# A change to a kernel

A Trainium2 kernel in raw Bass. Each change is traced through the code before it is run; then its result is given, and at the end why.

## The inputs

From the reference program:

~~~python
kernel_name = 'mk_xattn_ffn_d2_seqx_r4_3a98b7'
~~~

The reference program's inputs, by name, type and shape:

~~~text
x: float32 [4, 512, 512]
ctx_2048: float32 [4, 512, 512]
mask_BxS2_bk0: bool [4, 512]
L0_ffn_gate_w: float32 [1408, 512]
L0_ffn_up_w: float32 [1408, 512]
L0_ffn_down_w: float32 [512, 1408]
L0_ffn_gate_s: float32 [1408]
L0_ffn_up_s: float32 [1408]
L0_ffn_down_s: float32 [512]
L1_ffn_w_gate: float32 [2048, 512]
L1_ffn_w_up: float32 [2048, 512]
L1_ffn_w_down: float32 [512, 2048]
~~~

## The kernel

This version passes the check below. Parts that the changes do not touch are left out, as marked.

~~~python
import concourse.bass as bass
from concourse import mybir
from contextlib import ExitStack
T, D, B, S2 = 2048, 512, 4, 512
I0, I1 = 1408, 2048
P = 128
NT = T // P
TPB = NT // B
KD = D // P
C0, C1 = I0 // P, I1 // P
PAIRS = NT // 2
FP8_MAX, ACT_FLOOR, W_FLOOR = 448.0, 1e-4, 1e-6
Q_EPS, LN_EPS = 1e-5, 1e-5
HALF_OFFSET = 1536.0
ROUND_HALF = 2.0 ** 23 + 0x6600
ROUND_WHOLE = 2.0 ** 23 + 0x6600
# ... lines 17 to 22 left out
def fused_blocks(nc, x, ctx_t, ctx_n, mask, gate_t, up_t, down_t, gate_s, up_s, down_s,
                 wg_t, wu_t, wd_t, had512, had128, eye, half, out):
    fp32, bf16, fp16 = mybir.dt.float32, mybir.dt.bfloat16, mybir.dt.float16
# ... lines 26 to 28 left out
    AX = mybir.AxisListType
    RMAX, RADD = bass.bass_isa.ReduceOp.max, bass.bass_isa.ReduceOp.add
    with ExitStack() as ctx:
        def sb(name, shape, dt=fp32):
            return ctx.enter_context(nc.sbuf_tensor(name, shape, dt))
        def sem(name):
            return ctx.enter_context(nc.semaphore(name))
        X = sb("X", [P, NT, D])
        H512 = sb("H512", [P, KD, D], fp16)
# ... lines 38 to 47 stand in the diff
        ds_bc = sb("ds_bc", [P, D])
        one_bf = sb("one_bf", [1, P], bf16)
        ones = sb("ones", [16, P])
        one_f = ones[0:1, :]
        mbias = sb("mbias", [1, B * S2], bf16)
        vrow = sb("vrow", [1, B])
        valid = sb("valid", [P, B])
# ... lines 55 to 60 left out
        cmx = sb("cmx", [P, B, 16])
        cmx_top = sb("cmx_top", [16, B])
        cmx_diag = sb("cmx_diag", [16, B, 16])
        cinv = sb("cinv", [P, B, 16])
        csd = sb("csd", [P, B, 16])
        KB = 256
        arena = sb("arena", [P, 161 * KB])
        def cut(kb, words, dt=fp32):
            a = arena[:, int(kb * KB):int(kb * KB) + words]
            return a if dt == fp32 else a.bitcast(dt)
# ... lines 71 to 75 left out
        ctxT = cut(96, 4096).rearrange("p (e k m) -> p e k m", e=2, k=KD)
        wdq = cut(112, 4096).rearrange("p (e k m) -> p e k m", e=2, k=KD)
        a_xn = [cut(128 + 2 * u, 512) for u in range(2)]
        a_v = [cut(132 + 2 * u, 512) for u in range(2)]
        a_pow = cut(136, 512)
# ... lines 81 to 86 stand in the diff
        hh = cut(34, 2816, fp16).rearrange("p (c m) -> p c m", c=C0)
# ... lines 88 to 94 stand in the diff
        b_mark = [cut(16 + 4 * u, 1024, bf16) for u in range(2)]
        w1raw = [cut(24, 2048), cut(84, 2048)]
        Wg = cut(34, 4096, bf16).rearrange("p (k i) -> p k i", k=KD)
# ... lines 98 to 100 left out
        ctxs = cut(96, 16384).rearrange("p (e t k m) -> p e t k m", e=B, t=2, k=KD)
# ... lines 102 to 125 left out
        a_sm = sb("a_sm", [P, 2, 3, KD])
# ... lines 127 to 129 left out
        ps = ctx.enter_context(nc.psum_tensor("ps", [P, 8, 512], fp32))
        def bank(i):
            return ps[:, i, :]
        def bank4(i):
            return ps[:, i, :].rearrange("p (k m) -> p k m", k=4)
# ... lines 135 to 144 left out
        prep, ones_r, mask_r, wdq_r, eye16 = (
            sem(n) for n in ("prep", "ones_ready", "mask_ready", "wdq_ready", "eye16"))
        ds_ps, ds_r, valid_ps, valid_r = sem("ds_ps"), sem("ds_ready"), sem("valid_ps"), sem("valid_ready")
        c_amax0, c_amax, c_turned, c_top, c_all, c_small, c_scaled, c_grid = (
            sem("c_" + n) for n in ("amax0", "amax", "max_turned", "max_top", "all", "small", "scaled", "grid"))
        st_step, st_rstd = {}, {}
        for g in "abcd":
            st_step[g], st_rstd[g] = sem(g + "_stat"), sem(g + "_rstd")
        a_xn_r, a_smalls, a_v_r, a_round, a_xdq_r, a_tp, a_xT_r, a_mm, a_add = (
            sem("a_" + n) for n in ("xn_ready", "smalls", "v_ready", "rounding", "xdq_ready", "transposed", "xT_ready", "product", "added"))
        b_xn_r, b_tp, b_xh_r, b_xl_r, b_gu, b_sil_r, b_h_r, b_hh_r, b_hl_r, b_dn, b_scaled, b_add = (
            sem("b_" + n) for n in ("xn_ready", "transposed", "xh_ready", "xl_ready", "gate_up", "silu", "hidden", "hid_hi", "hid_lo", "down", "scaled", "added"))
        ctx2_in = sem("ctx2_in")
        c_xn_r, c_tp, c_xT_r, c_sc, c_neg, c_p_r, c_ptp, c_pT_r, c_ro, c_norm, c_add = (
            sem("c_" + n) for n in ("xn_ready", "transposed", "xT_ready", "scores", "neg_max", "probs", "probs_transposed", "pT_ready", "readout", "norm", "added"))
        d_xn_r, d_tp, d_xh_r, d_xl_r, d_f, d_fsm, d_fr, d_qtp, d_qT_r, d_gu, d_sil_r, d_h_r = (
            sem("d_" + n) for n in ("xn_ready", "transposed", "xh_ready", "xl_ready", "fwht", "front_smalls", "front_rounded", "q_transposed", "qT_ready", "gate_up", "silu", "hidden"))
        d_bf0, d_bfp, d_bfl = sem("d_butterfly_first"), sem("d_butterfly_pool"), sem("d_butterfly_last_tile")
        d_hl_r = sem("d_hT_low")
# ... lines 164 to 169 stand in the diff
        def tile_of(t, j):
            return t[:, bass.ds(j, 1), :].rearrange("p a d -> p (a d)")
        def wait(eng, s, v):
            if not isinstance(v, int) or v > 0:
                eng.wait_ge(s, v)
        def tiles(eng, body, lead, lag, start=None, stop=None):
# ... lines 176 to 181 left out
                    body(2 * pair + u, u)
            for k in range(end, NT + lag if stop is None else stop):
# ... lines 184 to 189 stand in the diff
            return t[:, e, :].unsqueeze(2).to_broadcast([P, 16, P])
        def at(k, n):
# ... lines 192 to 213 left out
            return w1_src[2][:, 4 * (n - 8):4 * (n - 8) + 4, :]
        @block.sync
# ... lines 216 to 222 stand in the diff
            sp.dma_start(X[:, 0, :], x_v[:, 0, :]).then_inc(x0_in[0], 16)
            for dst, src in ((mhalf[:, :], half), (I32[:, :], eye)):
                sp.dma_start(dst, src).then_inc(const_in, 16)
            sp.dma_start(X[:, 1, :], x_v[:, 1, :]).then_inc(x0_in[1], 16)
            sp.dma_start(ctxT[:, 0, 3, :], ctx_t[0][3 * P:4 * P, :]).then_inc(cT0_in[3], 16)
            sp.dma_start(X[:, 2:4, :], x_v[:, 2:4, :]).then_inc(x_in[0], 16)
# ... lines 229 to 233 left out
            sp.dma_start(H512[:, :, :], had512.rearrange("(k p) m -> p k m", p=P)).then_inc(had_in, 16)
            x_load(2)
            x_load(3)
            def w1a_load(k):
                if k >= 2:
                    sp.wait_ge(w1a_done, 3 * (k - 1))
# ... lines 240 to 251 stand in the diff
            for e in range(B):
                if e:
                    sp.wait_ge(ctx2_in, 32 * e)
                for t, src in enumerate((ctx_t, ctx_n)):
                    sp.dma_start(ctxs[:, B - 1 - e, t, :, :], src[e].rearrange("(k p) m -> p k m", p=P)).then_inc(ctx2_in, 16)
            sp.wait_ge(w1a_done, 3 * NT)
            sp.wait_ge(b_add, NT)
# ... lines 259 to 328 left out
        def _(act):
# ... lines 330 to 337 left out
            def context_back(e, b):
                act.wait_ge(c_round, rounds_by(e, b))
                for n in range(4):
                    last = nc.scalar.activation(wdq[:, e % 2, b, n * P:n * P + P], wdq[:, e % 2, b, n * P:n * P + P], ACT.Copy,
                                                scale=csd[:, e, 4 * b + n:4 * b + n + 1])
                last.then_inc(wdq_r, 1)
            def a_scale(j):
                u = j % 2
                act.wait_ge(a_smalls, 3 * j + 3)
                wait(act, a_round, 4 * j - 4)
                for b in range(KD):
                    nc.scalar.activation(a_v[u][:, b * P:b * P + P], a_xn[u][:, b * P:b * P + P], ACT.Copy,
                                         scale=a_sm[:, u, 2, b:b + 1]).then_inc(a_v_r, 1)
            def a_back(j):
                u = j % 2
                act.wait_ge(a_round, 4 * j + 4)
                wait(act, a_tp, j - 1)
                for b in range(KD):
                    nc.scalar.activation(a_xdq[u][:, b * P:b * P + P], a_q[u][:, b * P:b * P + P], ACT.Copy,
                                         scale=a_sm[:, u, 1, b:b + 1]).then_inc(a_xdq_r, 1)
            def a_evac(j):
# ... lines 359 to 367 stand in the diff
                                         accum_out=wabs[:, i, k:k + 1]).then_inc(w1a_done, 1)
            def b_evac(j):
                at = j % 4 * P
                act.wait_ge(b_tp, j + 1)
                wait(act, b_gu, C0 * (j // 2 - 1))
                nc.scalar.activation(xhT[:, :, at:at + P], bank4(2 + j % 2), ACT.Copy).then_inc(b_xh_r, 1)
            def b_silu(g, c):
                n = C0 * g + c
                act.wait_ge(b_gu, n + 1)
                wait(act, b_h_r, n - 1)
                nc.scalar.activation(b_sil[n % 2], bank(n % 2)[:, 0:2 * P], ACT.Silu, scale=gs[:, c:c + 1]).then_inc(b_sil_r, 1)
            def b_high(g, c):
                n, at = C0 * g + c, g % 2 * 2 * P
                act.wait_ge(b_h_r, n + 1)
                if c == 0:
# ... lines 383 to 434 stand in the diff
            a_scale(0)
            context_scaled(0, 1)
            context_scaled(0, 2)
            context_scaled(0, 3)
            a_scale(1)
            context_back(0, 0)
# ... lines 441 to 588 left out
        def _(dve):
# ... lines 590 to 600 left out
            def norm(g, j, u, dst, ready):
                r = room[g]
                dve.wait_ge(st_rstd[g], j + 1)
                V.tensor_scalar(dst, tile_of(X, j), mv[r][:, u, 0:1], rstd[r][:, u, :], ALU.subtract, ALU.mult).then_inc(ready, 1)
            def first_context_max(b):
                dve.wait_ge(cT0_in[b], 16)
                V.tensor_reduce(cmx[:, 0, 4 * b:4 * b + 4], ctxT[:, 0, b, :].rearrange("p (n m) -> p n m", m=P), AX.X, ALU.max,
                                apply_absolute_value=True).then_inc(c_amax0, 1)
            def context_max(e):
                dve.wait_ge(cT_in[e], 16)
# ... lines 611 to 622 stand in the diff
                w, grid = wdq[:, e % 2, b, :], ctxT[:, e % 2, b, :]
                dve.wait_ge(c_scaled, 4 * e + b + 1)
                V.tensor_scalar(grid.bitcast(i32), w.bitcast(i32), EXPONENT, None, ALU.bitwise_and).then_inc(c_grid, 1)
                dve.wait_ge(c_grid, 8 * e + 2 * b + 1)
                V.tensor_scalar(grid, grid, E4M3_LEAST, ROUND_E4M3, ALU.max, ALU.mult).then_inc(c_grid, 1)
            def context_rounding(e, b):
                w, grid = wdq[:, e % 2, b, :], ctxT[:, e % 2, b, :]
                dve.wait_ge(c_grid, 8 * e + 2 * b + 2)
                V.tensor_tensor(w, w, grid, ALU.add).then_inc(c_round, 1)
                dve.wait_ge(c_round, rounds_by(e, b) - 1)
                V.tensor_tensor(w, w, grid, ALU.subtract).then_inc(c_round, 1)
            def a_stats(j):
                if j < 2:
                    dve.wait_ge(x0_in[j], 16)
                else:
                    dve.wait_ge(x_in[j // 4], 16)
                stats("a", j, j % 2)
            def a_norm(j):
                u = j % 2
# ... lines 642 to 648 stand in the diff
                                apply_absolute_value=True).then_inc(a_smalls, 1)
                dve.wait_ge(a_smalls, n + 1)
                V.tensor_scalar(back, a, ACT_FLOOR, 1.0 / FP8_MAX, ALU.max, ALU.mult).then_inc(a_smalls, 1)
                dve.wait_ge(a_smalls, n + 2)
                V.reciprocal(to8, back).then_inc(a_smalls, 1)
            def a_grids(j):
                u, n = j % 2, 4 * j
                dve.wait_ge(a_v_r, 4 * j + 4)
                wait(dve, a_round, n)
                V.tensor_scalar(a_pow.bitcast(i32), a_v[u].bitcast(i32), EXPONENT, None, ALU.bitwise_and).then_inc(a_round, 1)
                dve.wait_ge(a_round, n + 1)
                V.tensor_scalar(a_grid, a_pow, E4M3_LEAST, ROUND_E4M3, ALU.max, ALU.mult).then_inc(a_round, 1)
            def a_rounding(j):
                u, n = j % 2, 4 * j
                dve.wait_ge(a_round, n + 2)
# ... lines 664 to 683 stand in the diff
            for b in range(KD):
                first_context_max(b)
            a_stats(1)
            context_top(0)
            a_norm(0)
            context_scales(0)
# ... lines 690 to 703 left out
            V.tensor_copy(I16[:, :], I32[:, :]).then_inc(eye16, 1)
            a_stats(2)
            a_residual(0)
            b_stats(0)
            a_norm(2)
# ... lines 709 to 717 stand in the diff
                V.tensor_scalar(mbias[:, :], mrow[:, :], 1.0, -MASKED, ALU.subtract, ALU.mult).then_inc(mask_r, 1)
            def weight_scales():
                dve.wait_ge(w1a_done, 3 * NT)
                V.tensor_reduce(wsum[:, :], wabs[:, :, :], AX.X, ALU.add).then_inc(prep, 1)
                dve.wait_ge(prep, 2)
                V.tensor_scalar(wscale[:, :], wtot[:, :], 1.0 / (D * I1), Q_EPS, ALU.mult, ALU.max).then_inc(prep, 1)
# ... lines 724 to 726 left out
            def b_hidden(g, c):
                n = C0 * g + c
                dve.wait_ge(b_sil_r, n + 1)
                wait(dve, b_hl_r, n - 1)
                V.scalar_tensor_tensor(b_h[n % 2], bank(n % 2)[:, 2 * P:4 * P], us[:, c:c + 1], b_sil[n % 2],
                                       ALU.mult, ALU.mult).then_inc(b_h_r, 1)
            def h_low(g, c):
                n, at = C0 * g + c, g % 2 * 2 * P
                dve.wait_ge(b_hh_r, n + 1)
                if c == 0:
                    wait(dve, b_dn, 2 * g - 2)
                V.tensor_tensor(hl[:, c, at:at + 2 * P], b_h[n % 2], hh[:, c, at:at + 2 * P], ALU.subtract).then_inc(b_hl_r, 1)
            def round_weights(n, u, i):
# ... lines 740 to 743 left out
                V.scalar_tensor_tensor(W1[:, bass.ds(n, 1), :].rearrange("p a w -> p (a w)"), w1raw[u], thr[:, bass.ds(i, 1)],
                                       b_mark[u], ALU.is_gt, ALU.subtract).then_inc(w1_done, 1)
            def b_down(j):
                t = j % 4
                dve.wait_ge(b_dn, j + 1)
                wait(dve, b_add, j - 1)
                V.tensor_tensor(b_tmp[t % 2], bank(6 + t % 2), ds_bc[:, :], ALU.mult).then_inc(b_scaled, 1)
# ... lines 751 to 832 stand in the diff
            def c_body(k, u):
                w = 1 - u
# ... lines 835 to 1025 left out
        def _(pe):
            M = nc.tensor.matmul
            def transposes(dst, src, eye_sb, done):
                for b in range(KD):
                    last = nc.tensor.transpose(dst[:, b, :], src[:, b * P:b * P + P], eye_sb)
                last.then_inc(done, 1)
            def a_turn(j):
# ... lines 1033 to 1062 stand in the diff
            def gate_up_b(g, c):
                n, at = C0 * g + c, g % 2 * 2 * P
                wait(pe, b_h_r, n - 1)
                for i, W in enumerate((gW, uW)):
                    order = [(part, b) for b in range(KD) for part in (xhT, xlT)]
                    if n == 0:
                        order = [(part, b) for part in (xhT, xlT) for b in range(KD)]
                    for part, b in order:
                        if n == 0 and i == 0 and b == 0:
                            pe.wait_ge(b_xh_r if part is xhT else b_xl_r, 2)
                        last = M(bank(n % 2)[:, 2 * P * i:2 * P * i + 2 * P], W[:, b, c * P:c * P + P], part[:, b, at:at + 2 * P],
                                 start=(b == 0 and part is xhT), stop=(b == KD - 1 and part is xlT))
                last.then_inc(b_gu, 1)
# ... lines 1076 to 1081 stand in the diff
                    for part in (hh, hl):
                        last = M(bank(6 + j % 2), part[:, c, at:at + P], dW[:, c, :],
# ... lines 1084 to 1123 stand in the diff
                w = 1 - u
                if on(k + 1):
                    pe.wait_ge(c_xn_r, k + 2)
                    wait(pe, c_xT_r, k)
                    transposes(bank4(w), c_xn[w], I32[:, :], c_tp)
# ... lines 1129 to 1177 left out
            def q_turn(j):
                pe.wait_ge(d_fr, j + 1)
                for b in range(KD):
                    last = nc.tensor.transpose(qT_bank[:, b, :], drh[:, b, :, 0], I16[:, :])
                last.then_inc(d_qtp, 1)
            def gate_up(k, u, n):
# ... lines 1184 to 1186 left out
                for i, W in enumerate((Wg, Wu)):
                    for b in range(KD):
                        last = M(bank(2 * (n % 2) + i), d_qT[u][:, b, :], W[:, b, D * n:D * n + D],
                                 start=(b == 0), stop=(b == KD - 1))
                last.then_inc(d_gu, 1)
            pe.wait_ge(const_in, 32)
            max_turn(0)
            pe.wait_ge(ones_r, 2)
            max_spread(0)
# ... lines 1196 to 1204 stand in the diff
            b_turn(1)
            pe.wait_ge(gu_in, 32)
            for g in range(PAIRS):
                b_group(g)
            pe.wait_ge(b_scaled, NT)
            pe.wait_ge(valid_r, 1)
# ... lines 1211 to 1345 left out
~~~

## The check

Each version is built for the chip and then run in the instruction-level simulator with its race detector on. The run must end, and the outputs must be finite and agree with the reference within bounds. A version can fail by a data race, a semaphore race, a deadlock, NaN or inf, wrong values, a read of memory that it has not written, or a refusal by the build. The simulator fills memory that was never written with NaN and refuses most reads of bytes that still belong to an earlier tile. The race detector takes semaphore waits and drains, with what follows from them, as order. Queue order serves between TensorE's matmuls and transposes, except in the row-tile case below; on another engine it does not order a compute instruction's write after an earlier compute instruction's read, whatever the distance. It also counts as data races, when nothing orders them, two engines on one PSUM bank and 32-partition quadrant, reads included; two matmuls from different row tiles of one tiling mode into one bank and quadrant; and two Pool instructions in which different Q7 cores both read or both write the same 16 partitions, the cores being counted from each operand's start partition. A wait on an engine's compute instruction covers its earlier compute instructions. Most reads of SBUF or PSUM bytes last written under another tensor's name are refused, padding included.

## Change 1, to the kernel above

~~~diff
--- before.py
+++ after.py
@@ -38,10 +38,11 @@
         I32 = sb("I32", [P, P])
         I16 = sb("I16", [P, P], fp16)
         mhalf = sb("mhalf", [P, 1])
-        bn, mv, carrier, ve, rstd = {}, {}, {}, {}, {}
+        bn, mv, carrier, ve, rstd, shift = {}, {}, {}, {}, {}, {}
         for r in ("a", "b"):
             bn[r], mv[r], carrier[r] = sb("bn_" + r, [P, 2, 6]), sb("mv_" + r, [P, 2, 2]), sb("carrier_" + r, [P, 2])
             ve[r], rstd[r] = sb("ve_" + r, [P, 2, 1]), sb("rstd_" + r, [P, 2, 1])
+            shift[r] = sb("shift_" + r, [P, 2, 1])
         room = {"a": "a", "b": "b", "c": "a", "d": "b"}
         gs = sb("gs", [P, C0])
         us = sb("us", [P, C0])
@@ -81,6 +82,8 @@
         a_grid = cut(138, 512)
         a_t = cut(140, 512)
         a_q = [cut(142 + 2 * u, 512) for u in range(2)]
+        a_qh = [cut(142 + 2 * u, 256, fp16) for u in range(2)]
+        a_xqT = [cut(150 + 2 * u, 256, fp16).rearrange("p (k m) -> p k m", k=KD) for u in range(2)]
         a_xdq = [cut(146 + 2 * u, 512) for u in range(2)]
         a_xT = [cut(150 + 2 * u, 512).rearrange("p (k m) -> p k m", k=KD) for u in range(2)]
         w1a = [cut(84 + 6 * u, 1536).rearrange("p (w m) -> p w m", w=3) for u in range(2)]
@@ -88,7 +91,8 @@
         hl = cut(45, 2816, fp16).rearrange("p (c m) -> p c m", c=C0)
         xhT = cut(56, 1024, fp16).rearrange("p (k m) -> p k m", k=KD)
         xlT = cut(60, 1024, fp16).rearrange("p (k m) -> p k m", k=KD)
-        b_xn = [cut(64 + 2 * t, 512) for t in range(4)]
+        b_xn = [cut(64 + 2 * u, 512) for u in range(2)]
+        b_xh, b_xl = ([cut(kb + u, 256, fp16) for u in range(2)] for kb in (68, 70))
         b_sil = [cut(72 + 2 * u, 256) for u in range(2)]
         b_h = [cut(76 + 2 * u, 256) for u in range(2)]
         b_tmp = [cut(80 + 2 * u, 512) for u in range(2)]
@@ -164,6 +168,10 @@
         d_htp, d_hT_r, d_y, d_Y_r, d_ysm, d_yr, d_yqtp, d_yqT_r, d_dn, d_add = (
             sem("d_" + n) for n in ("h_transposed", "hT_ready", "y_product", "odd_chunks_ready", "y_smalls", "y_rounded", "yq_transposed", "yqT_ready", "down", "added"))
         d_yq_r, d_yT = sem("d_yq_ready"), [sem("d_yT_first_half"), sem("d_yT_second_half")]
+        a_shift, b_shift = sem("a_shift"), sem("b_shift")
+        a_qT, b_hT = ([sem(f"{n}_turned{u}") for u in range(2)] for n in ("a_queue", "b_queue"))
+        a_part = sem("a_part_added")
+        c_hi_r, c_lo_r = sem("c_high"), sem("c_low")
         out_done = sem("out_done")
         x_v = x.rearrange("(t p) d -> p t d", p=P)
         out_v = out.rearrange("(t p) d -> p t d", p=P)
@@ -184,6 +192,8 @@
                 body(k, k % 2)
         def rounds_by(e, b):
             return 8 * e + 2 * b + 2
+        def context_part(e, b, low):
+            return ctxT[:, e % 2, b, :].bitcast(fp16)[:, D * low:D * low + D]
         def blocks(t, e):
             return t[:, e, :, :].rearrange("p k (n m) -> p (k n) m", m=P)
         def spread(t, e):
@@ -216,7 +226,7 @@
         def _(sp):
             def ctx_load(e):
                 if e >= 2:
-                    sp.wait_ge(wdq_r, KD * (e - 1))
+                    sp.wait_ge(a_mm, TPB * (e - 1))
                 sp.dma_start(ctxT[:, e % 2, :, :], ctx_t[e].rearrange("(k p) m -> p k m", p=P)).then_inc(cT_in[e], 16)
             def x_load(e):
                 sp.dma_start(X[:, TPB * e:TPB * e + TPB, :], x_v[:, TPB * e:TPB * e + TPB, :]).then_inc(x_in[e], 16)
@@ -240,12 +250,37 @@
                 for i in range(2):
                     sp.dma_start(w1a[k % 2][:, i, :], w1_src[i][:, k // 4, D * (k % 4):D * (k % 4) + D]).then_inc(w1a_in[k % 2], 16)
                 sp.dma_start(w1a[k % 2][:, 2, :], w1_src[2][:, k, :]).then_inc(w1a_in[k % 2], 16)
-            for k in range(NT):
-                if k == 2:
-                    ctx_load(2)
-                elif k == 5:
-                    ctx_load(3)
+            def a_turn(j):
+                u = j % 2
+                sp.wait_ge(a_round, 4 * j + 4)
+                sp.wait_ge(a_mm, j - 1)
+                sp.dma_start_transpose(a_xqT[u], a_qh[u]).then_inc(a_qT[u], 16)
+            def b_turn(j):
+                u, at = j % 2, j % 4 * P
+                sp.wait_ge(b_xh_r, j + 1)
+                wait(sp, b_gu, C0 * (j // 2 - 1))
+                sp.dma_start_transpose(xhT[:, :, at:at + P], b_xh[u]).then_inc(b_hT[u], 16)
+                sp.wait_ge(b_xl_r, j + 1)
+                sp.dma_start_transpose(xlT[:, :, at:at + P], b_xl[u]).then_inc(b_hT[u], 16)
+            def b_group(g):
+                n0, n1 = 2 * g + 2, 2 * g + 3
+                sums = (0, 0, 3, 5, 8, 10, 13, 16, 16)
+                a_turn(n0)
+                if sums[g] + 0 < sums[g + 1] and sums[g] + 0 + 2 < NT:
+                    w1a_load(sums[g] + 2)
+                a_turn(n1)
+                if sums[g] + 1 < sums[g + 1] and sums[g] + 1 + 2 < NT:
+                    w1a_load(sums[g] + 3)
+                b_turn(n0)
+                if sums[g] + 2 < sums[g + 1] and sums[g] + 2 + 2 < NT:
+                    w1a_load(sums[g] + 4)
+                b_turn(n1)
+                if g in (0, 2):
+                    ctx_load(2 + g // 2)
+            for k in range(2):
                 w1a_load(k)
+            for g in range(PAIRS - 1):
+                b_group(g)
             sp.wait_ge(mask_r, 2)
             sp.wait_ge(ds_ps, 1)
             sp.wait_ge(a_add, NT)
@@ -359,9 +394,24 @@
                 act.wait_ge(a_tp, j + 1)
                 wait(act, a_mm, j - 1)
                 nc.scalar.activation(a_xT[j % 2], bank4(4), ACT.Copy).then_inc(a_xT_r, 1)
+            def a_normal(j):
+                act.wait_ge(a_shift, j - 1)
+                wait(act, a_v_r, 4 * j - 4)
+                nc.scalar.activation(a_xn[j % 2], tile_of(X, j), ACT.Identity, bias=shift["a"][:, j % 2, :],
+                                     scale=rstd["a"][:, j % 2, :]).then_inc(a_xn_r, 1)
+            def b_normal(j):
+                u = j % 2
+                act.wait_ge(b_shift, j - 1)
+                act.wait_ge(b_xl_r, j - 1)
+                nc.scalar.activation(b_xn[u], tile_of(X, j), ACT.Identity, bias=shift["b"][:, u, :],
+                                     scale=rstd["b"][:, u, :]).then_inc(b_xn_r, 1)
+                act.wait_ge(b_xn_r, j + 1)
+                wait(act, b_hT[u], 32 * (j // 2 - 1))
+                nc.scalar.activation(b_xh[u], b_xn[u], ACT.Copy).then_inc(b_xh_r, 1)
+            def context_high(e, b):
+                act.wait_ge(wdq_r, KD * e + b + 1)
+                nc.scalar.activation(context_part(e, b, 0), wdq[:, e % 2, b, :], ACT.Copy).then_inc(c_hi_r, 1)
             def weight_sums(k):
-                if k >= NT:
-                    return
                 act.wait_ge(w1a_in[k % 2], 48 * (k // 2) + 48)
                 for i in range(3):
                     nc.scalar.activation(w1a[k % 2][:, i, :], w1a[k % 2][:, i, :], ACT.Abs,
@@ -383,52 +433,92 @@
                     wait(act, b_dn, 2 * g - 2)
                 nc.scalar.activation(hh[:, c, at:at + 2 * P], b_h[n % 2], ACT.Copy).then_inc(b_hh_r, 1)
             def b_group(g):
-                n0, n1, more = 2 * g + 2, 2 * g + 3, g + 1 < PAIRS
-                odd, e, following = g % 2 == 1, (g + 2) // 2, (g + 3) // 2
-                sums = (0, 0, 3, 5, 8, 10, 13, 16)
-                for c in range(C0):
-                    b_silu(g, c)
-                    if c >= 1:
-                        b_high(g, c - 1)
-                    if more:
-                        if c == 2:
-                            a_back(n0)
-                        if c == 4:
-                            a_evac(n0)
-                            a_scale(n1)
-                        if c == 7:
-                            a_back(n1)
-                        if c == 9:
-                            a_evac(n1)
-                        if g == 0 and c in (3, 5, 6, 9):
-                            context_scaled(1, (3, 5, 6, 9).index(c))
-                        if g == 1 and c in (3, 5):
-                            context_back(1, 2 + c // 5)
-                        if g in (3, 5) and c == 0:
-                            context_back(e, 3)
-                        if c in (0, 6, 9):
-                            k = sums[g] + (0, 6, 9).index(c)
-                            if k < sums[g + 1]:
-                                weight_sums(k)
-                    elif c == 6:
-                        act.wait_ge(valid_ps, 1)
-                        nc.scalar.activation(valid[:, :], bank(2)[:, 0:B], ACT.Copy).then_inc(valid_r, 1)
-                b_high(g, C0 - 1)
-                if more:
-                    if odd and following < B:
-                        for b in range(KD):
-                            context_scaled(following, b)
-                    elif g in (2, 4):
-                        for b in range(3):
-                            context_back(e, b)
-                    elif g == 0:
-                        context_back(1, 0)
-                    if n0 + 2 < NT:
-                        a_scale(n0 + 2)
-                    b_evac(n0)
-                    b_evac(n1)
-                    if g == 0:
-                        context_back(1, 1)
+                more, odd, e, following, n0, n1 = g + 1 < PAIRS, g % 2 == 1, (g + 2) // 2, (g + 3) // 2, 2 * g + 2, 2 * g + 3
+                sums = (0, 0, 3, 5, 8, 10, 13, 16, 16)
+                b_silu(g, 0)
+                if g in (3, 5):
+                    context_back(e, 3)
+                    context_high(e, 3)
+                if g == 0:
+                    context_high(0, 0)
+                b_silu(g, 1)
+                b_high(g, 0)
+                if g == 1:
+                    context_back(1, 2)
+                    context_high(1, 2)
+                if g == 0:
+                    context_high(0, 1)
+                b_silu(g, 2)
+                b_high(g, 1)
+                if g == 0:
+                    context_high(0, 2)
+                b_silu(g, 3)
+                b_high(g, 2)
+                if g == 1:
+                    context_back(1, 3)
+                    context_high(1, 3)
+                if g == 0:
+                    context_high(0, 3)
+                if more:
+                    a_normal(n1)
+                if g == 0:
+                    context_scaled(1, 0)
+                b_silu(g, 4)
+                b_high(g, 3)
+                if sums[g] < sums[g + 1]:
+                    weight_sums(sums[g])
+                b_silu(g, 5)
+                b_high(g, 4)
+                if more:
+                    a_scale(n1)
+                if g == 0:
+                    context_scaled(1, 1)
+                b_silu(g, 6)
+                b_high(g, 5)
+                if g == 0:
+                    context_scaled(1, 2)
+                if not more:
+                    act.wait_ge(valid_ps, 1)
+                    nc.scalar.activation(valid[:, :], bank(6)[:, 0:B], ACT.Copy).then_inc(valid_r, 1)
+                b_silu(g, 7)
+                b_high(g, 6)
+                if sums[g] + 1 < sums[g + 1]:
+                    weight_sums(sums[g] + 1)
+                b_silu(g, 8)
+                b_high(g, 7)
+                if g == 0:
+                    context_scaled(1, 3)
+                b_silu(g, 9)
+                b_high(g, 8)
+                if more:
+                    b_normal(n0)
+                b_silu(g, 10)
+                b_high(g, 9)
+                if sums[g] + 2 < sums[g + 1]:
+                    weight_sums(sums[g] + 2)
+                b_high(g, 10)
+                if more:
+                    b_normal(n1)
+                if n0 + 2 < NT:
+                    a_normal(n0 + 2)
+                    a_scale(n0 + 2)
+                if g == 0:
+                    context_back(1, 0)
+                    context_high(1, 0)
+                    context_back(1, 1)
+                    context_high(1, 1)
+                if not odd and e < B and g:
+                    context_back(e, 0)
+                    context_high(e, 0)
+                    context_back(e, 1)
+                    context_high(e, 1)
+                    context_back(e, 2)
+                    context_high(e, 2)
+                if odd and following < B:
+                    context_scaled(following, 0)
+                    context_scaled(following, 1)
+                    context_scaled(following, 2)
+                    context_scaled(following, 3)
             for b in range(KD - 1):
                 act.dma_start(ctxT[:, 0, b, :], ctx_t[0][b * P:b * P + P, :]).then_inc(cT0_in[b], 16)
             context_scaled(0, 0)
@@ -611,12 +701,12 @@
                 V.tensor_reduce(cmx[:, e, :], blocks(ctxT, e % 2), AX.X, ALU.max, apply_absolute_value=True).then_inc(c_amax, 1)
             def context_top(e):
                 dve.wait_ge(c_turned, e + 1)
-                V.tensor_reduce(cmx_top[:, e:e + 1], ps[0:16, 2, 0:P], AX.X, ALU.max).then_inc(c_top, 1)
+                V.tensor_reduce(cmx_top[:, e:e + 1], ps[0:16, 6, 0:P], AX.X, ALU.max).then_inc(c_top, 1)
                 dve.wait_ge(c_top, 2 * e + 1)
                 V.tensor_scalar(cmx_diag[:, e, :], I32[0:16, 0:16], cmx_top[:, e:e + 1], None, ALU.mult).then_inc(c_top, 1)
             def context_scales(e):
                 dve.wait_ge(c_all, e + 1)
-                V.tensor_scalar(csd[:, e, :], ps[:, 2, 256:272], W_FLOOR, 1.0 / FP8_MAX, ALU.max, ALU.mult).then_inc(c_small, 1)
+                V.tensor_scalar(csd[:, e, :], ps[:, 6, 256:272], W_FLOOR, 1.0 / FP8_MAX, ALU.max, ALU.mult).then_inc(c_small, 1)
                 dve.wait_ge(c_small, 2 * e + 1)
                 V.reciprocal(cinv[:, e, :], csd[:, e, :]).then_inc(c_small, 1)
             def context_grid(e, b):
@@ -642,7 +732,9 @@
                 wait(dve, a_v_r, 4 * j - 4)
                 wait(dve, a_xdq_r, 4 * j - 4)
                 norm("a", j, u, a_xn[u], a_xn_r)
-                n = 3 * j
+                a_smalls_of(j)
+            def a_smalls_of(j):
+                u, n = j % 2, 3 * j
                 a, back, to8 = (a_sm[:, u, i, :] for i in range(3))
                 dve.wait_ge(a_xn_r, j + 1)
                 V.tensor_reduce(a, a_xn[u].rearrange("p (b m) -> p b m", m=P), AX.X, ALU.max,
@@ -664,20 +756,41 @@
                 V.tensor_tensor(a_t, a_v[u], a_grid, ALU.add).then_inc(a_round, 1)
                 dve.wait_ge(a_round, n + 3)
                 wait(dve, a_xdq_r, 4 * j - 4)
-                V.tensor_tensor(a_q[u], a_t, a_grid, ALU.subtract).then_inc(a_round, 1)
+                if j >= 4:
+                    dve.wait_ge(a_qT[u], 16 * (j // 2 - 1))
+                V.tensor_tensor(a_q[u] if j < 2 else a_qh[u], a_t, a_grid, ALU.subtract).then_inc(a_round, 1)
             def a_residual(j):
                 dve.wait_ge(a_mm, j + 1)
                 V.tensor_tensor(tile_of(X, j), tile_of(X, j), bank(5), ALU.add).then_inc(a_add, 1)
+            def a_parts(j, half):
+                u = j % 2
+                for b in (2 * half, 2 * half + 1):
+                    if b == 0:
+                        dve.wait_ge(a_mm, j + 1)
+                    else:
+                        dve.wait_ge(a_part, 3 * (j - 2) + b)
+                    V.scalar_tensor_tensor(tile_of(X, j), bank(2 + b), a_sm[:, u, 1, b:b + 1], tile_of(X, j),
+                                           ALU.mult, ALU.add).then_inc(a_add if b == KD - 1 else a_part, 1)
+            def center(g, j, done):
+                r, u = room[g], j % 2
+                dve.wait_ge(st_rstd[g], j + 1)
+                V.scalar_tensor_tensor(shift[r][:, u, :], mv[r][:, u, 0:1], -1.0, rstd[r][:, u, :],
+                                       ALU.mult, ALU.mult).then_inc(done, 1)
             def b_stats(j):
                 dve.wait_ge(a_add, j + 1)
                 stats("b", j, j % 2)
             def b_norm(j):
                 wait(dve, b_tp, j - 3)
-                norm("b", j, j % 2, b_xn[j % 4], b_xn_r)
+                norm("b", j, j % 2, b_xn[j % 2], b_xn_r)
+            def first_low(j):
+                dve.wait_ge(b_xh_r, j + 1)
+                V.tensor_tensor(xlT[:, :, j * P:j * P + P], bank4(2 + j), xhT[:, :, j * P:j * P + P], ALU.subtract).then_inc(b_xl_r, 1)
             def b_low(j):
-                at = j % 4 * P
                 dve.wait_ge(b_xh_r, j + 1)
-                V.tensor_tensor(xlT[:, :, at:at + P], bank4(2 + j % 2), xhT[:, :, at:at + P], ALU.subtract).then_inc(b_xl_r, 1)
+                V.tensor_tensor(b_xl[j % 2], b_xn[j % 2], b_xh[j % 2], ALU.subtract).then_inc(b_xl_r, 1)
+            def context_low(e, b):
+                dve.wait_ge(c_hi_r, KD * e + b + 1)
+                V.tensor_tensor(context_part(e, b, 1), wdq[:, e % 2, b, :], context_part(e, b, 0), ALU.subtract).then_inc(c_lo_r, 1)
             V.memset(ones[:, :], 1.0).then_inc(ones_r, 1)
             V.memset(one_bf[:, :], 1.0).then_inc(ones_r, 1)
             a_stats(0)
@@ -709,9 +822,9 @@
             b_norm(0)
             a_residual(1)
             b_stats(1)
-            b_low(0)
+            first_low(0)
             b_norm(1)
-            b_low(1)
+            first_low(1)
             def mask_rows():
                 dve.wait_ge(row_in, 64)
                 V.tensor_reduce(vrow[:, :], mrow[:, :].rearrange("p (e m) -> p e m", e=B), AX.X, ALU.max).then_inc(mask_r, 1)
@@ -751,82 +864,128 @@
                 dve.wait_ge(b_scaled, j + 1)
                 V.tensor_tensor(tile_of(X, j), tile_of(X, j), b_tmp[t % 2], ALU.add).then_inc(b_add, 1)
             def b_group(g):
-                n0, n1, more = 2 * g + 2, 2 * g + 3, g + 1 < PAIRS
-                odd, e, following = g % 2 == 1, (g + 2) // 2, (g + 3) // 2
-                for c in range(C0):
-                    if c == 0 and g:
-                        b_down(2 * g - 1)
-                    b_hidden(g, c)
-                    if c >= 1:
-                        h_low(g, c - 1)
-                    if more:
-                        if c == 0:
-                            a_grids(n0)
-                        if c == 1:
-                            a_rounding(n0)
-                        if c == 2:
-                            a_stats(n1)
-                        if c == 3:
-                            a_norm(n1)
-                        if c == 5:
-                            a_grids(n1)
-                        if c == 6:
-                            a_rounding(n1)
-                        if c == 7:
-                            a_residual(n0)
-                            b_stats(n0)
-                        if c == 9:
-                            b_norm(n0)
-                        if g == 0:
-                            if c == 0:
-                                context_top(1)
-                            if c == 2:
-                                context_scales(1)
-                            if c == 4:
-                                context_grid(1, 0)
-                            if c == 8:
-                                context_rounding(1, 0)
-                            if c == 10:
-                                context_grid(1, 1)
-                        elif g == 1 and c in (2, 4):
-                            context_rounding(1, 1 + c // 2)
-                        elif not odd and e < B:
-                            if c in (4, 6, 8):
-                                context_grid(e, c // 2 - 2)
-                                context_rounding(e, c // 2 - 2)
-                        if odd and following < B:
-                            if c == 6:
-                                context_max(following)
-                            if c == 9:
-                                context_top(following)
-                        if g == 6 and c == 6:
-                            mask_rows()
-                    elif c == 2:
-                        weight_scales()
-                h_low(g, C0 - 1)
+                more, odd, e, following, n0, n1 = g + 1 < PAIRS, g % 2 == 1, (g + 2) // 2, (g + 3) // 2, 2 * g + 2, 2 * g + 3
+                if more:
+                    a_grids(n0)
+                    a_rounding(n0)
+                if g:
+                    b_down(2 * g - 1)
+                b_hidden(g, 0)
+                if g == 0:
+                    context_top(1)
+                if g in (3, 5):
+                    context_low(e, 3)
+                if g == 1:
+                    context_rounding(1, 2)
+                    context_rounding(1, 3)
+                if g == 0:
+                    context_low(0, 0)
+                b_hidden(g, 1)
+                h_low(g, 0)
+                if g == 0:
+                    context_low(0, 1)
+                    context_low(0, 2)
+                if more:
+                    a_stats(n1)
+                if g == 1:
+                    context_low(1, 2)
+                b_hidden(g, 2)
+                h_low(g, 1)
+                if g == 0:
+                    context_scales(1)
+                    context_low(0, 3)
+                if more:
+                    center("a", n1, a_shift)
+                if g == 1:
+                    context_low(1, 3)
+                if not more:
+                    weight_scales()
+                b_hidden(g, 3)
+                h_low(g, 2)
+                if more:
+                    a_smalls_of(n1)
+                if not odd and e < B and g:
+                    context_grid(e, 0)
+                    context_rounding(e, 0)
+                b_hidden(g, 4)
+                h_low(g, 3)
+                if g == 0:
+                    context_grid(1, 0)
+                if more:
+                    a_parts(n0, 0)
+                b_hidden(g, 5)
+                h_low(g, 4)
+                if more:
+                    a_grids(n1)
+                if not odd and e < B and g:
+                    context_grid(e, 1)
+                    context_rounding(e, 1)
+                if more:
+                    a_parts(n0, 1)
+                b_hidden(g, 6)
+                h_low(g, 5)
+                if more:
+                    b_stats(n0)
+                    a_rounding(n1)
+                if g == 6:
+                    mask_rows()
+                b_hidden(g, 7)
+                h_low(g, 6)
+                if odd and following < B:
+                    context_max(following)
+                if g == 0:
+                    context_rounding(1, 0)
+                b_hidden(g, 8)
+                h_low(g, 7)
+                if more:
+                    center("b", n0, b_shift)
+                if odd and following < B:
+                    context_top(following)
+                if not odd and e < B and g:
+                    context_grid(e, 2)
+                    context_rounding(e, 2)
+                b_hidden(g, 9)
+                h_low(g, 8)
+                if more:
+                    a_parts(n1, 0)
+                    b_low(n0)
+                if g == 0:
+                    context_grid(1, 1)
+                b_hidden(g, 10)
+                h_low(g, 9)
+                if more:
+                    a_parts(n1, 1)
+                h_low(g, 10)
                 if odd and following < B:
                     context_scales(following)
                 if more:
-                    a_residual(n1)
                     b_stats(n1)
-                    if n0 + 2 < NT:
-                        a_stats(n0 + 2)
-                    b_norm(n1)
-                    if n0 + 2 < NT:
-                        a_norm(n0 + 2)
-                    if g == 0:
-                        context_rounding(1, 1)
-                        dve.wait_ge(ds_r, 1)
-                    elif not odd and e < B:
-                        context_grid(e, 3)
-                    b_low(n0)
+                if n0 + 2 < NT:
+                    a_stats(n0 + 2)
+                if more:
+                    center("b", n1, b_shift)
+                if n0 + 2 < NT:
+                    center("a", n0 + 2, a_shift)
+                if more:
                     b_low(n1)
+                if n0 + 2 < NT:
+                    a_smalls_of(n0 + 2)
+                if g == 0:
+                    context_rounding(1, 1)
+                    context_grid(1, 2)
+                    context_grid(1, 3)
+                    context_low(1, 0)
+                    context_low(1, 1)
+                if not odd and e < B and g:
+                    context_grid(e, 3)
+                    context_rounding(e, 3)
+                    context_low(e, 0)
+                    context_low(e, 1)
+                    context_low(e, 2)
+                if g == 0:
+                    dve.wait_ge(ds_r, 1)
+                if more:
                     b_down(2 * g)
-                    if g == 0:
-                        context_grid(1, 2)
-                        context_grid(1, 3)
-                    elif not odd and e < B:
-                        context_rounding(e, 3)
             context_max(1)
             for g in range(PAIRS):
                 b_group(g)
@@ -1033,30 +1192,41 @@
                 pe.wait_ge(a_xdq_r, 4 * j + 4)
                 wait(pe, a_xT_r, j)
                 transposes(bank4(4), a_xdq[j % 2], I32[:, :], a_tp)
-            def a_product(j):
-                e, u = j // 4, j % 2
+            def first_product(j):
                 pe.wait_ge(a_xT_r, j + 1)
                 wait(pe, a_add, j)
                 for b in range(KD):
-                    if e == 0 or j % 4 == 0:
-                        pe.wait_ge(wdq_r, KD * e + b + 1)
-                    last = M(bank(5), a_xT[u][:, b, :], wdq[:, e % 2, b, :], start=(b == 0), stop=(b == KD - 1))
+                    if j == 0:
+                        pe.wait_ge(wdq_r, b + 1)
+                    last = M(bank(5), a_xT[j][:, b, :], wdq[:, 0, b, :], start=(b == 0), stop=(b == KD - 1))
+                last.then_inc(a_mm, 1)
+            def a_product(j):
+                e, u = j // 4, j % 2
+                pe.wait_ge(a_qT[u], 16 * (j // 2))
+                pe.wait_ge(a_add, j)
+                for b in range(KD):
+                    if j == 2 or j % 4 == 0:
+                        pe.wait_ge(c_lo_r, KD * e + b + 1)
+                    for low in range(2):
+                        last = M(bank(2 + b), a_xqT[u][:, b, :], context_part(e, b, low), start=(low == 0), stop=(low == 1))
                 last.then_inc(a_mm, 1)
             def max_turn(e):
                 if e == 0:
                     pe.wait_ge(c_amax0, KD)
                 else:
                     pe.wait_ge(c_amax, e)
-                nc.tensor.transpose(ps[0:16, 2, 0:P], cmx[:, e, :], I32[:, :]).then_inc(c_turned, 1)
+                if e >= 2:
+                    pe.wait_ge(b_scaled, 4 * e - 7)
+                nc.tensor.transpose(ps[0:16, 6, 0:P], cmx[:, e, :], I32[:, :]).then_inc(c_turned, 1)
             def max_spread(e):
                 pe.wait_ge(c_top, 2 * e + 2)
-                M(ps[:, 2, 256:272], ones[:, :], cmx_diag[:, e, :], start=True, stop=True).then_inc(c_all, 1)
+                M(ps[:, 6, 256:272], ones[:, :], cmx_diag[:, e, :], start=True, stop=True).then_inc(c_all, 1)
             def b_turn(j):
                 pe.wait_ge(b_xn_r, j + 1)
                 wait(pe, b_xl_r, j - 1)
-                if j % 2 == 0:
-                    pe.wait_ge(c_small, 2 * (1 if j == 2 else min((j + 4) // 4, B - 1) if j else 0) + 2)
-                transposes(bank4(2 + j % 2), b_xn[j % 4], I32[:, :], b_tp)
+                if j == 0:
+                    pe.wait_ge(c_small, 2)
+                transposes(bank4(2 + j % 2), b_xn[j % 2], I32[:, :], b_tp)
             def fill_wait(spare, n):
                 for _ in range(n):
                     M(bank(spare)[:, 0:P], I32[:, :], I32[:, :], start=True, stop=True)
@@ -1076,6 +1246,8 @@
             def b_down(j):
                 g, at = j // 2, j % 4 * P
                 wait(pe, b_scaled, j - 1)
+                if j == 0 or j % 4 == 2 and (j + 6) // 4 < B:
+                    pe.wait_ge(c_small, 2 * max((j + 6) // 4, 1) + 2)
                 for c in range(C0):
                     if j % 2 == 0:
                         pe.wait_ge(b_hl_r, C0 * g + c + 1)
@@ -1084,40 +1256,41 @@
                                  start=(c == 0 and part is hh), stop=(c == C0 - 1 and part is hl))
                 last.then_inc(b_dn, 1)
             def b_group(g):
-                n0, n1, more = 2 * g + 2, 2 * g + 3, g + 1 < PAIRS
-                odd, following = g % 2 == 1, (g + 3) // 2
+                more, odd, following, n0, n1 = g + 1 < PAIRS, g % 2 == 1, (g + 3) // 2, 2 * g + 2, 2 * g + 3
                 if g:
-                    pe.wait_ge(b_xl_r, 2 * g + 2)
-                for c in range(C0):
-                    gate_up_b(g, c)
-                    if more:
-                        if c == 4:
-                            a_turn(n0)
-                        if c == 6:
-                            a_product(n0)
-                        if g == 0 and c == 2:
-                            max_spread(1)
-                        if c == 9:
-                            a_turn(n1)
-                        if c == 10:
-                            a_product(n1)
-                        if g == 0 and c == 0:
-                            max_turn(1)
-                        if odd and following < B and c == 8:
-                            max_turn(following)
-                        if odd and following < B and c == 10:
-                            max_spread(following)
-                    elif c == 4:
-                        pe.wait_ge(mask_r, 2)
-                        M(bank(2)[:, 0:B], one_f, vrow[:, :], start=True, stop=True).then_inc(valid_ps, 1)
+                    for u in range(2):
+                        pe.wait_ge(b_hT[u], 32 * g)
+                gate_up_b(g, 0)
+                if g == 0:
+                    max_turn(1)
+                gate_up_b(g, 1)
+                gate_up_b(g, 2)
+                if g == 0:
+                    max_spread(1)
+                gate_up_b(g, 3)
+                gate_up_b(g, 4)
+                if not more:
+                    pe.wait_ge(mask_r, 2)
+                    M(bank(6)[:, 0:B], one_f, vrow[:, :], start=True, stop=True).then_inc(valid_ps, 1)
+                if more:
+                    a_product(n0)
+                gate_up_b(g, 5)
+                gate_up_b(g, 6)
+                gate_up_b(g, 7)
+                gate_up_b(g, 8)
+                if odd and following < B:
+                    max_turn(following)
+                if more:
+                    a_product(n1)
+                gate_up_b(g, 9)
+                gate_up_b(g, 10)
+                if odd and following < B:
+                    max_spread(following)
                 if g == 0:
                     pe.wait_ge(dn_in, 16)
                     pe.wait_ge(ds_r, 1)
                 b_down(2 * g)
-                if more:
-                    b_turn(n0)
-                    b_turn(n1)
-                else:
+                if not more:
                     c_body(-1, 1)
                 b_down(2 * g + 1)
             def c_body(k, u):
@@ -1196,9 +1369,9 @@
             pe.wait_ge(row_in, 64)
             M(bank(7), one_f, ds_row[:, :], start=True, stop=True).then_inc(ds_ps, 1)
             a_turn(0)
-            a_product(0)
+            first_product(0)
             a_turn(1)
-            a_product(1)
+            first_product(1)
             pe.wait_ge(eye16, 1)
             b_turn(0)
             fill_wait(0, 12)
~~~

### Trace

1. Hunks in order.
- Allocation: `shift["a"]` and `shift["b"]`, [P,2,1].
- Cuts: `a_qh[u]` over `a_q[u]`; `a_xqT[u]` over `a_xT[u]`; `b_xn` drops from four slots to two; `b_xh` at 68/69 and `b_xl` at 70/71.
- Semaphores: `a_shift`, `b_shift`, `a_qT[u]`, `b_hT[u]`, `a_part`, `c_hi_r`, `c_lo_r`.
- `context_part`: fp16 halves of a `ctxT` row.
- SP: `ctx_load` waits on `a_mm`; DMA transposes by SP; `w1a_load` spread over groups.
- ACT: `a_normal`, `b_normal`, `context_high`; `b_group` unrolled. `a_back`, `a_evac` and `b_evac` are gone from it.
- DVE: context maxima move to bank 6; `a_smalls_of` split from `a_norm`; `a_rounding` writes `a_qh`; `a_parts`, `center`, `first_low`, `b_low`, `context_low`; `b_group` unrolled.
- PE: `first_product`, `a_product` over banks 2 to 5, `max_turn`/`max_spread` in bank 6, `b_down` waits on `c_small`, `b_group` unrolled.

2. Cuts. KB is 256 words. `b_xn` covers 64 to 68, `b_xh` 68 to 70, `b_xl` 70 to 72, and `b_sil` begins at 72. There is no overlap. The added named tensors are 16 bytes per partition.

3. Transpose operands. `a_qh[u]` is [128,512] fp16 and its target is [128,4,128] fp16 in SBUF, issued from SP. The Trainium skill's DMA page asks for a 2-byte dtype, an SBUF destination, a partition count in multiples of 16 and 32-byte alignment. The cuts start on whole 1 KiB units, and `xhT[:, :, at:at + P]` starts at multiples of 256 bytes, so these conditions hold. All the added transposes come from SP, one stream. Whether the left-out lines issue another stream at this time is not visible.

4. Does transpose 2 overwrite `a_xT[0]` too early? SP waits `a_mm >= j - 1`, which is 1 for tile 2, so `first_product(0)` has finished reading. Tile 3 waits for 2, which is equally enough. PE then waits `a_qT[u] >= 16 * (j // 2)`, 16 for both tiles, the full count of one DMA.

5. PSUM in group 0. `a_product(2)` writes banks 2 to 5. Banks 2 and 3 were last read by `first_low(0)` and `first_low(1)`; `gate_up_b(0, 0)` waits `b_xl_r >= 2` before it. Bank 4 is covered by `a_xT_r >= 2` in `first_product(1)`. Bank 5 is covered by `pe.wait_ge(a_add, j)`, with value 2. Bank 6: `b_turn(0)` waits `c_small >= 2` before `max_turn(1)`, and `b_down(0)` waits `c_small >= 4`, after `context_scales(1)` has read. These places are ordered.

6. Context halves for context 0. `context_high(0, b)` waits `wdq_r >= b + 1`, which follows the rounding that read the grid in the same `ctxT` row. `context_low` waits `c_hi_r >= b + 1`. PE waits `c_lo_r` up to 4 at tile 2. Every byte the product reads is written first.

7. Now the new counter `a_shift`. Its only increment is in `center("a", j, a_shift)`. The left-out lines are untouched by the diff and cannot name a semaphore it introduces. Tile 2 is still normalised in the prologue by the printed `a_norm(2)`, which uses `norm` and does not touch `a_shift`. Calls in order:
- DVE group 0, after `h_low(0, 1)`: `center("a", 3, a_shift)`, value 1.
- DVE group 0, near the end: `center("a", 4, a_shift)`, value 2.
- DVE group 1: tile 5, value 3, and so on. The value after tile j is j - 2.

8. What does ACT ask for? `a_normal(j)` has `act.wait_ge(a_shift, j - 1)`. Its first call is `a_normal(3)` in group 0, after `b_high(0, 2)`, and it waits for 2. `center("a", 3, ...)` supplies only 1, so ACT stays there until `center("a", 4, ...)`.

9. Can DVE reach that second `center`? After `center("a", 3, ...)` it runs `b_hidden(0, 3)` and `h_low(0, 2)`, then `a_smalls_of(3)`, which has `dve.wait_ge(a_xn_r, j + 1)`, value 4. The increments of `a_xn_r` are `a_norm(0)`, `a_norm(1)` and `a_norm(2)`, giving 3. The fourth is the end of `a_normal(3)`, the instruction ACT has not issued. DVE waits for ACT, and ACT waits for a DVE instruction further down DVE's own queue. That cycle does not depend on timing.

10. Does any other increment break the cycle? `b_shift` is separate. For comparison, `center("b", 2, b_shift)` is the first b call and gives 1, with `b_normal(2)` asking for `j - 1` = 1; that pair matches because b's DVE-side prologue ends at tile 1. The a side's prologue ends at tile 2, so its formula is one too high.

11. A second place on the a side. `a_rounding(j)` keeps `wait(dve, a_xdq_r, 4 * j - 4)`. The only printed increments are in `a_back`, four per tile. Its calls for tiles 2 to 15 left ACT's `b_group`, and the untouched prologue served tiles 0 and 1, so the counter ends at 8. Tile 3 asks for 8 and passes; tile 4, at the start of DVE group 1, asks for 12. That would also never be met, but later than step 9.

12. Remaining places. `w1a_load(2)` waits `w1a_done >= 3`, met by `weight_sums(0)` in ACT group 1. `ctx_load(2)` waits `a_mm >= 4`, after tile 3's product, the last reader of context 0's halves. `b_xh[u]` reuse waits `b_hT[u] >= 32 * (j // 2 - 1)`, the sum of both transposes of the earlier tile. `a_parts` chains tile 2 through `a_part` 1, 2, 3 and then `a_add`. No unordered access shows here.

13. Weighing. The build operands look legal and the group 0 accesses before the stop are ordered. The first fault met is the ACT/DVE cycle on `a_shift` and `a_xn_r` in group 0, certain on every schedule; the `a_xdq_r` wait stands behind it. The forecast is that the run never ends: ACT is held at `a_shift >= 2` with value 1, DVE at `a_xn_r >= 4` with value 3, and PE and SP behind them.

Verdict before the run: it deadlocks (chance of passing: 3 in 100).

### Result

The version deadlocked.

~~~text
DeadlockException: Deadlock detected!
simulate(): machine quiescent with 55 timeline(s) still parked — deadlock:
  core 0 I-2442: parked on SemWait { wait: SyncWait { sync_type: semaphore, id: 152, ant_name: Some("a_xn_ready"), wait_mode: sem_ge_imm, wait_value: Some(4), wait_reg: None }, receive_overhead_ns: 7 }
  core 0 I-397: parked on SemWait { wait: SyncWait { sync_type: semaphore, id: 146, ant_name: Some("b_stat"), wait_mode: sem_ge_imm, wait_value: Some(12), wait_reg: None }, receive_overhead_ns: 35 }
[cut]
~~~

## Trying a fix

Steps 7 to 9 found it: I-2442, parked on `a_xn_ready` at 4, is DVE's `a_smalls_of(3)`. `b_stat` at 12 belongs to another line, I-397; the message is cut. `a_normal` must ask for `j - 2`. Step 11's `a_xdq_r` wait must end at tile 3.

~~~diff
--- before.py
+++ after.py
@@ -396,5 +396,5 @@
                 nc.scalar.activation(a_xT[j % 2], bank4(4), ACT.Copy).then_inc(a_xT_r, 1)
             def a_normal(j):
-                act.wait_ge(a_shift, j - 1)
+                act.wait_ge(a_shift, j - 2)
                 wait(act, a_v_r, 4 * j - 4)
                 nc.scalar.activation(a_xn[j % 2], tile_of(X, j), ACT.Identity, bias=shift["a"][:, j % 2, :],
@@ -756,6 +756,7 @@
                 V.tensor_tensor(a_t, a_v[u], a_grid, ALU.add).then_inc(a_round, 1)
                 dve.wait_ge(a_round, n + 3)
-                wait(dve, a_xdq_r, 4 * j - 4)
-                if j >= 4:
+                if j < 4:
+                    wait(dve, a_xdq_r, 4 * j - 4)
+                else:
                     dve.wait_ge(a_qT[u], 16 * (j // 2 - 1))
                 V.tensor_tensor(a_q[u] if j < 2 else a_qh[u], a_t, a_grid, ALU.subtract).then_inc(a_round, 1)
~~~

`center("a", 3, a_shift)` now meets the wait of `a_normal(3)`, and each later tile matches its own `center`. Tiles 2 and 3 still wait for `a_back` to have read `a_q`; from tile 4 on, `a_qT` at its full count covers the last reader of `a_qh`. The other printed counters recount correctly over the groups. The risk is a left-out wait on a counter that now stops early, or a hidden race in the later groups. Chance of passing: 77 in 100.

The patched version passed the check.

The pass confirms that both waits are now met and that the later groups hide no further fault from the check; the patched version was not run on a chip. The patch cures the fault and gives up no part of the change: each tile waits for its own shift. No run tested either hunk alone, so the need for the `a_xdq_r` hunk rests on the count, which takes the left-out prologue to call `a_back` twice.

## Why change 1 failed

The deciding rule comes from the code: no increment can come from behind a wait that needs it. Before the change `a_norm` issued both the normalisation and the maxima on VectorE, so the `a_xn_r` wait was met by an earlier instruction of the same queue. The old `a_xdq_r` wait was met because `a_back` ran for every tile. A chip would hang too; the Trainium skill's page on debugging hangs lists unsatisfiable semaphore waits as a cause.

The trace in hindsight. The forecast before the run was right, and step 9 decided it, on the counts of steps 7 and 8. Its value of 3 takes `a_norm(1)` to stand in the left-out prologue lines; the wait parked at 4 agrees with that. Step 10's comparison with `b_shift` holds as well, and step 5's `c_small >= 4` in `b_down(0)` recounts correctly.

Step 11 named a second fault, which the first one hid. In the patched version the wait is confined to tiles below 4. The final count of 8 rests on `a_back` calls for tiles 0 and 1, which stand in left-out prologue lines.

The failing run stopped in group 0 and could not settle the order of all the accesses in steps 4, 5 and 12. The patched version ran to the end with no race reported, which agrees with those steps.

To carry over. When a change moves a stage to another engine and adds a semaphore that starts after a prologue, count its increments from the first tile that really makes one, and compare the first wait with that count. When the producer calls of an old semaphore are removed, check each wait that still names it against its final value.
